# A change to a kernel

A Trainium2 kernel in Tile for eight cores. Each change is traced through the code before it is run; then its result is given, and at the end why.

## The inputs

From the reference program:

~~~python
kernel_name = 'mk_seq_preln_d1_jaxref_r8_780300'
~~~

The reference program's inputs, by name, type and shape, before any split over the cores:

~~~text
L0_attn_x: bfloat16 [1, 1024, 256]
L0_attn_W_q: bfloat16 [256, 256]
L0_attn_W_kv: bfloat16 [256, 256]
L0_attn_W_o: bfloat16 [256, 256]
L0_ffn_ln1_w: bfloat16 [256]
L0_ffn_ln2_w: bfloat16 [256]
L0_ffn_Wq: bfloat16 [256, 256]
L0_ffn_Wk: bfloat16 [256, 256]
L0_ffn_Wv: bfloat16 [256, 256]
L0_ffn_Wo: bfloat16 [256, 256]
L0_ffn_A: bfloat16 [256, 16]
L0_ffn_B: bfloat16 [16, 1024]
L0_ffn_W_in_base: bfloat16 [1024, 256]
L0_ffn_W_up_base: bfloat16 [1024, 256]
L0_ffn_W_down: bfloat16 [256, 1024]
~~~

## The kernel

This version passes the check below.

~~~python
import numpy as np
import ml_dtypes
from concourse import mybir
import concourse.bass as bass
from concourse.replica_groups import CoreAddress, get_dma_mask_from_physical, logical_to_physical_core_id
AF = mybir.ActivationFunctionType
AL = mybir.AluOpType
AX = mybir.AxisListType
BF = mybir.dt.bfloat16
F32 = mybir.dt.float32
EN = mybir.EngineType
NEG = -1.0e30
ONES2 = 1.0019378662109375
ALL8 = ("core_a", "core_b", "hbm")
def input_shard_spec():
    return {"L0_attn_x": (None, ALL8, None)}
def _constants():
    j = np.arange(8)
    d = np.arange(16)
    c = np.cos(2 * np.pi * np.outer(d, j) / 16)
    s = np.sin(2 * np.pi * np.outer(d, j) / 16)
    alt = (-1.0) ** d
    dre, dim = c / 4.0, -s / 4.0
    dim[:, 0] = alt / 4.0
    ga1, ga2, gb = c / 8.0, -c / 8.0, -s / 8.0
    ga1[:, 0] = 1.0 / 16
    ga2[:, 0] = alt / 16
    gb[:, 0] = 0.0
    e8 = np.eye(8)
    dft = np.concatenate([np.kron(e8, dre), np.kron(e8, dim)], 1)
    inv = np.concatenate([np.kron(e8, ga1), np.kron(e8, ga2), np.kron(e8, gb)], 1)
    w = np.array([1.0] + [2.0] * 7)
    ss = np.kron(np.eye(16), np.outer(w, np.ones(8)))
    ident = np.eye(128)
    i = np.arange(128)
    mask = np.where(i[None, :] <= i[:, None], 0.0, NEG)
    def halves(m):
        h = m.reshape(2, 64, 128).transpose(1, 0, 2).reshape(64, 256)
        return np.concatenate([h, h], 0)
    idh, mkh = halves(ident), halves(mask)
    for p in (63, 127):
        idh[p, 128:192], idh[p, 192:256] = 1.0, 0.0
        mkh[p, 192:256] = NEG
    bdm = (i[:, None] // 16 == np.arange(8)[None, :]).astype(float)
    crit = np.concatenate([dft, ident, ss], 1)
    rest = np.concatenate([inv, idh, mkh, bdm], 1)
    cen = np.concatenate([np.eye(256) - 1.0 / 256, np.full((256, 1), 1.0 / 256)], 1)
    sgn = np.concatenate([np.full((256,), -1.0), [1.0]])
    cen = np.concatenate([cen[:128], cen[128:], np.broadcast_to(sgn, (128, 257))], 1)
    before = (np.arange(8)[None, :] < np.arange(8)[:, None]).astype(np.float32)
    before = np.ascontiguousarray(np.broadcast_to(before[:, None, :], (8, 128, 8)))
    return crit.astype(ml_dtypes.bfloat16), rest.astype(ml_dtypes.bfloat16), cen.astype(ml_dtypes.bfloat16), before
def kernel(tc, ins, outs):
    nc = tc.nc
    out = outs[0]
    crit_np, rest_np, cen_np, before_np = _constants()
    crit_d = nc.inline_tensor(crit_np, name="c_crit")
    rest_d = nc.inline_tensor(rest_np, name="c_rest")
    cen_d = nc.inline_tensor(cen_np, name="c_cen")
    before_d = nc.inline_tensor(before_np, name="c_before")
    groups = [list(range(8))]
    mm = nc.tensor.matmul
    with tc.sbuf_pool(name="sb", bufs=1) as sb, tc.psum_pool(name="ps", bufs=1) as ps:
        uid = [0]
        def psum(tag, shape, dt=F32):
            uid[0] += 1
            return ps.tile(shape, dt, name=f"{tag}{uid[0]}", tag=tag, bufs={"nat": 2, "st": 3, "o": 1}[tag])
        def act(o, i, func, **kw):
            nc.scalar.activation(out=o, in_=i, func=func, **kw)
        def evac(eng, o, i):
            if eng == "a":
                act(o, i, AF.Copy)
            else:
                nc.vector.tensor_copy(out=o, in_=i)
        def sbt(name, shape, dt=BF):
            return sb.tile(shape, dt, name=name)
        x_sb = sbt("x_sb", [128, 256])
        crit = sbt("crit", [128, 384])
        rest = sbt("rest", [128, 712])
        cen = sbt("cen", [128, 771])
        wq1 = sbt("wq1", [128, 2, 256])
        wkv1 = sbt("wkv1", [128, 2, 256])
        wo1 = sbt("wo1", [128, 2, 256])
        before = sbt("before", [128, 8], F32)
        lnw = sbt("lnw", [128, 4])
        lnf = sbt("lnf", [128, 4], F32)
        wqk = sbt("wqk", [128, 4, 256])
        wv = sbt("wv", [128, 2, 256])
        woa = sbt("woa", [128, 2, 256])
        amat = sbt("amat", [128, 2, 16])
        bmat = sbt("bmat", [16, 1024])
        win = sbt("win", [128, 8, 256])
        wup = sbt("wup", [128, 8, 256])
        wdn = sbt("wdn", [128, 2, 1024])
        tot_all = sbt("tot_all", [128, 8, 2], F32)
        qk = sbt("qk", [128, 2, 8, 128])
        vall = sbt("vall", [128, 8, 34])
        mod_all = sbt("mod_all", [128, 8, 16])
        out_all = sbt("out_all", [128, 8, 256])
        wz = sbt("wz", [128, 128])
        eps = sbt("eps", [128, 2], F32)
        ones = sbt("ones", [128, 128], F32)
        mxt = [sbt(f"mxt{i}", [128, 3, 128]) for i in range(3)]
        dft, ident, ssw = crit[:, 0:128], crit[:, 128:256], crit[:, 256:384]
        inv = rest[:, 0:192]
        idh = rest[:, 192:448].rearrange("p (a b) -> p a b", a=2)
        mkh = rest[:, 448:704].rearrange("p (a b) -> p a b", a=2)
        bdm = rest[:, 704:712]
        order = tc.manual_schedule(engines={EN.PE, EN.Activation, EN.DVE, EN.Pool, EN.SP})
        coll = tc.collective(
            replica_groups=groups,
            shared_outs=[tot_all[:], qk[:], vall[:], mod_all[:], out_all[:]],
            sems=7,
        )
        with order:
            nc.scalar.preload_act_table_set("natural_log_exp_and_others")
            nc.sync.dma_start(out=x_sb[:], in_=ins["L0_attn_x"][0, :, :])
            nc.sync.dma_start(out=crit[:], in_=crit_d[:, :])
            nc.sync.dma_start(out=wkv1[:], in_=ins["L0_attn_W_kv"][:, :].rearrange("(b p) i -> p b i", p=128))
            nc.sync.dma_start(out=wq1[:], in_=ins["L0_attn_W_q"][:, :].rearrange("(b p) i -> p b i", p=128))
            nc.sync.dma_start(out=wo1[:], in_=ins["L0_attn_W_o"][:, :].rearrange("(b p) i -> p b i", p=128))
            nc.sync.dma_start(out=cen[:], in_=cen_d[:, :])
            nc.sync.dma_start(out=rest[:], in_=rest_d[:, :])
            nc.vector.memset(wz[:].bitcast(F32), 0.0)
            nc.vector.memset(eps[:, 0:1], 1e-5)
            nc.vector.memset(eps[:, 1:2], 1e-11)
            nc.vector.memset(qk[:, 0].rearrange("p a b -> p (a b)").bitcast(F32), 0.0)
            nc.gpsimd.memset(qk[:, 1].rearrange("p a b -> p (a b)").bitcast(F32), ONES2)
            nc.gpsimd.memset(vall[:].rearrange("p a b -> p (a b)").bitcast(F32), ONES2)
            for t in mxt:
                nc.gpsimd.memset(t[:].rearrange("p a b -> p (a b)").bitcast(F32), 0.0)
            nc.vector.memset(ones[:], 1.0)
            for n, key in enumerate(("L0_ffn_Wq", "L0_ffn_Wk")):
                nc.sync.dma_start(out=wqk[:, 2 * n:2 * n + 2, :], in_=ins[key][:, :].rearrange("(b p) i -> p b i", p=128))
            nc.sync.dma_start(out=wv[:], in_=ins["L0_ffn_Wv"][:, :].rearrange("(b p) i -> p b i", p=128))
            nc.sync.dma_start(out=woa[:], in_=ins["L0_ffn_Wo"][:, :].rearrange("(b p) i -> p b i", p=128))
            pid = nc.sync.partition_id()
            nc.sync.dma_start(out=before[:], in_=before_d[bass.ds(pid, 1), :, :].rearrange("a p r -> (a p) r"))
            nc.gpsimd.dma_start(out=amat[:], in_=ins["L0_ffn_A"][:, :].rearrange("(b p) i -> p b i", p=128))
            with nc.allow_non_contiguous_dma(reason="small strided parameter loads"):
                nc.gpsimd.dma_start(out=lnw[:, 0:2], in_=ins["L0_ffn_ln1_w"][:].rearrange("(b p) -> p b", p=128))
                nc.gpsimd.dma_start(out=lnw[:, 2:4], in_=ins["L0_ffn_ln2_w"][:].rearrange("(b p) -> p b", p=128))
            nc.gpsimd.tensor_copy(out=lnf[:], in_=lnw[:])
            nc.gpsimd.dma_start(out=bmat[:], in_=ins["L0_ffn_B"][:, :])
        with coll as cc, tc.manual_schedule(engines={EN.PE, EN.Activation, EN.DVE, EN.Pool, EN.SP}):
            st6 = sbt("st6", [128, 6], F32)
            mv = sbt("mv", [128, 2], F32)
            rs = sbt("rs", [128, 1], F32)
            xl = sbt("xl", [128, 256])
            nc.vector.bn_stats(out=st6[:], in_=x_sb[:])
            nc.vector.bn_aggr(out=mv[:], in_=st6[:])
            act(rs[:], mv[:, 1:2], AF.Ln, bias=eps[:, 0:1])
            act(rs[:], rs[:], AF.Exp, scale=-0.5)
            nc.vector.tensor_scalar(out=xl[:], in0=x_sb[:], scalar1=mv[:, 0:1], scalar2=rs[:], op0=AL.subtract, op1=AL.mult)
            dmean = sbt("dmean", [128, 2, 128])
            nc.gpsimd.tensor_scalar(out=dmean[:, 0], in0=ident, scalar1=mv[:, 0:1], scalar2=None, op0=AL.mult)
            dm32 = sbt("dm32", [128, 128], F32)
            nc.gpsimd.tensor_scalar(out=dm32[:], in0=ident, scalar1=mv[:, 0:1], scalar2=None, op0=AL.mult)
            nc.gpsimd.tensor_tensor(out=dmean[:, 1], in0=dm32[:], in1=dmean[:, 0], op=AL.subtract)
            wf = sbt("wf", [128, 2, 2, 2, 128])
            xt = sbt("xt", [128, 2, 128])
            ob = psum("o", [128, 512])
            def warm(n, dst=None):
                d = psum("st", [128, 128])[:] if dst is None else dst
                for _ in range(n):
                    mm(d, lhsT=wz[:], rhs=wz[:], start=True, stop=True)
            def fold(n, w):
                for ib in range(2):
                    p = psum("st", [128, 2, 128])
                    for o in range(2):
                        mm(p[:, :, 64 * o:64 * o + 64], lhsT=w[:, o, ib * 128:(ib + 1) * 128],
                           rhs=dft.rearrange("p (c f) -> p c f", c=2), start=True, stop=True)
                    evac("ad"[ib], wf[:, n, ib], p[:])
            def spectra(n):
                p = psum("nat", [128, 2, 128])[:]
                for c in range(2):
                    for ib in range(2):
                        mm(p[:, c, :], lhsT=wf[:, n, ib, c, :], rhs=xt[:, ib, :], start=ib == 0, stop=ib == 1)
                sq = sbt(f"sq{n}", [128, 2, 128])
                act(sq[:], p, AF.Square)
                return p, sq
            def norms(n, sq):
                s_p = psum("st", [128, 128])
                for c in range(2):
                    mm(s_p[:], lhsT=ssw, rhs=sq[:, c], start=c == 0, stop=c == 1)
                r = sbt(f"rn{n}", [128, 128], F32)
                act(r[:], s_p[:], AF.Ln)
                act(r[:], r[:], AF.Exp, scale=-0.5)
                return r
            warm(22)
            fold(0, wkv1)
            xt_p = psum("nat", [128, 2, 128], BF)
            for b in range(2):
                nc.tensor.transpose(xt_p[:, b, :], xl[:, b * 128:(b + 1) * 128], ident)
            nc.vector.tensor_copy(out=xt[:], in_=xt_p[:])
            fold(1, wq1)
            spk, sqk = spectra(0)
            spq, sqq = spectra(1)
            rk = norms(0, sqk)
            wot = sbt("wot", [128, 2, 257])
            for vb in range(2):
                p = psum("st", [128, 257])
                for o in range(2):
                    mm(p[:], lhsT=wo1[:, o, vb * 128:(vb + 1) * 128], rhs=cen[:, 257 * o:257 * o + 257], start=o == 0, stop=o == 1)
                nc.vector.tensor_copy(out=wot[:, vb], in_=p[:])
            wof = sbt("wof", [128, 3, 257])
            def wofold(m):
                p = psum("st", [128, 257])
                for vb in range(2):
                    mm(p[64 * vb:64 * vb + 64, :], lhsT=inv[:, 64 * m:64 * m + 64], rhs=wot[:, vb, :], start=True, stop=True)
                return p
            rq = norms(1, sqq)
            kn = sbt("kn", [128, 2, 128], F32)
            tot = sbt("tot", [128, 2], F32)
            for c in range(2):
                nc.vector.tensor_tensor_reduce(out=kn[:, c, :], in0=spk[:, c, :], in1=rk[:], scale=1.0, scalar=0.0,
                                               op0=AL.mult, op1=AL.add, accum_out=tot[:, c:c + 1])
            cc.remote_dma_broadcast_einops(tot_all[:], tot[:], remote_sem=cc.sems[0], repeat="R p c -> S p R c")
            cc.wait_inc(cc.sems[0], 16, acquire=[tot_all[:]])
            nc.vector.memset(win[0:1, 0, 0:1], 0.0)
            src = ins["L0_ffn_W_in_base"][:, :].rearrange("(b p) i -> p b i", p=128)
            for h in range(4):
                nc.sync.dma_start(out=win[:, 2 * h:2 * h + 2, :], in_=src[:, 2 * h:2 * h + 2, :])
            src = ins["L0_ffn_W_up_base"][:, :].rearrange("(b p) i -> p b i", p=128)
            for h in range(4):
                nc.sync.dma_start(out=wup[:, 2 * h:2 * h + 2, :], in_=src[:, 2 * h:2 * h + 2, :])
            src = ins["L0_ffn_W_down"][:, :].rearrange("(b p) i -> p b i", p=128)
            for b in range(2):
                for h in range(2):
                    nc.sync.dma_start(out=wdn[:, b, 512 * h:512 * h + 512], in_=src[:, b, 512 * h:512 * h + 512])
            w0 = wofold(0)
            act(wof[:, 0], w0[:], AF.Copy)
            w1 = wofold(1)
            act(wof[:, 1], w1[:], AF.Copy)
            w2 = wofold(2)
            act(wof[:, 2], w2[:], AF.Copy)
            x1_p = ob[:, 0:257]
            for z in range(2):
                mm(x1_p, lhsT=dmean[:, z], rhs=cen[:, 514:771], start=z == 0, stop=False)
            mm(x1_p[:, 0:256], lhsT=ident, rhs=x_sb[:], start=False, stop=False)
            qn = sbt("qn", [128, 2, 128], F32)
            kc = sbt("kc", [128, 2, 128], F32)
            nc.vector.tensor_tensor(out=qn[:], in0=spq, in1=rq[:, None, :].to_broadcast([128, 2, 128]), op=AL.mult)
            for c in range(2):
                nc.vector.tensor_tensor_scan(out=kc[:, c, :], data0=ones[:], data1=kn[:, c, :], initial=0.0, op0=AL.mult, op1=AL.add)
            wqkt = sbt("wqkt", [128, 2, 2, 2, 128])
            for n in range(2):
                tp = psum("st", [128, 2, 256], BF)
                for ib in range(2):
                    for vb in range(2):
                        nc.tensor.transpose(tp[:, ib, vb * 128:(vb + 1) * 128], wqk[:, 2 * n + vb, ib * 128:(ib + 1) * 128], ident)
                for ib in range(2):
                    evac("a", wqkt[:, n, ib].rearrange("p b (s d) -> p b s d", s=8), tp[:, ib].rearrange("p (s b d) -> p b s d", s=8, b=2))
            wint = sbt("wint", [128, 2, 1024])
            wupt = sbt("wupt", [128, 2, 1024])
            wdnt = sbt("wdnt", [128, 8, 256])
            def wtr(dst, src, ib, hf, eng):
                tp = psum("st", [128, 4, 128], BF)
                for f in range(4):
                    nc.tensor.transpose(tp[:, f, :], src[:, 4 * hf + f, ib * 128:(ib + 1) * 128], ident)
                evac(eng, dst[:, ib, 512 * hf:512 * hf + 512].rearrange("p (f c) -> p f c", f=4), tp[:])
            def wtd(q, eng):
                tp = psum("nat", [128, 4, 256], BF)
                for f in range(4):
                    for o in range(2):
                        fb = 4 * q + f
                        nc.tensor.transpose(tp[:, f, o * 128:(o + 1) * 128], wdn[:, o, fb * 128:(fb + 1) * 128], ident)
                evac(eng, wdnt[:, 4 * q:4 * q + 4, :], tp[:])
            pm = sbt("pm", [128, 2, 8], F32)
            pref = sbt("pref", [128, 2], F32)
            for c in range(2):
                nc.vector.tensor_tensor_reduce(out=pm[:, c, :], in0=tot_all[:, :, c], in1=before[:], scale=1.0, scalar=0.0,
                                               op0=AL.mult, op1=AL.add, accum_out=pref[:, c:c + 1])
            pr = sbt("pr", [128, 2, 2, 128])
            for c in range(2):
                nc.vector.scalar_tensor_tensor(out=pr[:, c], in0=kc[:, c:c + 1, :].to_broadcast([128, 2, 128]), scalar=pref[:, c:c + 1],
                                               in1=qn[:], op0=AL.add, op1=AL.mult)
            terms = [(0, 0, 0), (0, 1, 2), (1, 0, 2), (1, 1, 1)]
            for n, (kcix, qix, m) in enumerate(terms):
                mm(x1_p, lhsT=pr[:, kcix, qix, :], rhs=wof[:, m, :], start=False, stop=n == 3)
            rs2 = sbt("rs2", [128, 3], F32)
            junk = sbt("junk", [128, 256])
            act(junk[:], x1_p[:, 0:256], AF.Square, accum_out=rs2[:, 2:3])
            act(rs2[:, 0:1], rs2[:, 2:3], AF.Ln, scale=(1.0 + 1e-6) / 256, bias=eps[:, 1:2])
            act(rs2[:, 0:1], rs2[:, 0:1], AF.Exp, scale=-0.5)
            wtr(wint, win, 0, 0, "d")
            m_p = psum("st", [128, 2, 16])
            for vb in range(2):
                for o in range(2):
                    mm(m_p[:, vb, :], lhsT=woa[:, o, vb * 128:(vb + 1) * 128], rhs=amat[:, o, :], start=o == 0, stop=o == 1)
            m_sb = sbt("m_sb", [128, 2, 16])
            nc.vector.tensor_copy(out=m_sb[:], in_=m_p[:])
            bd = sbt("bd", [128, 2, 8, 16])
            for vb in range(2):
                nc.gpsimd.tensor_tensor(out=bd[:, vb], in0=m_sb[:, vb:vb + 1, :].to_broadcast([128, 8, 16]),
                                        in1=bdm[:, :, None].to_broadcast([128, 8, 16]), op=AL.mult)
            wtr(wint, win, 0, 1, "d")
            u = sbt("u", [128, 256])
            ut1 = sbt("ut1", [128, 2, 128])
            ut2 = sbt("ut2", [128, 2, 128])
            ut_p = []
            for b in range(2):
                sl = slice(b * 128, (b + 1) * 128)
                nc.vector.tensor_scalar(out=u[:, sl], in0=x1_p[:, sl], scalar1=rs2[:, 0:1], scalar2=None, op0=AL.mult)
                ut_p.append(psum("st", [128, 128], BF))
                nc.tensor.transpose(ut_p[b][:], u[:, sl], ident)
            for b in range(2):
                nc.vector.tensor_scalar(out=ut1[:, b], in0=ut_p[b][:], scalar1=lnf[:, b:b + 1], scalar2=None, op0=AL.mult)
            wvt_p = psum("st", [128, 2, 256])
            for ib in range(2):
                for vb in range(2):
                    mm(wvt_p[:, ib, vb * 128:(vb + 1) * 128], lhsT=wv[:, vb, ib * 128:(ib + 1) * 128],
                       rhs=bd[:, vb].rearrange("p h c -> p (h c)"), start=True, stop=True)
            wvt = sbt("wvt", [128, 2, 256])
            qk_s = [sbt(f"qk_s{b}", [128, 2, 128]) for b in range(2)]
            qk_p = [psum("nat", [128, 2, 128]) for b in range(2)]
            for ib in range(2):
                for b in range(2):
                    for n in range(2):
                        mm(qk_p[b][:, n, :], lhsT=wqkt[:, n, ib, b, :], rhs=ut1[:, ib, :], start=ib == 0 and n == 0, stop=ib == 1 and n == 1)
            for b in range(2):
                evac("da"[b], qk_s[b][:], qk_p[b][:])
            act(wvt[:], wvt_p[:], AF.Copy)
            for b in range(2):
                nc.vector.tensor_scalar(out=ut2[:, b], in0=ut_p[b][:], scalar1=lnf[:, 2 + b:3 + b], scalar2=None, op0=AL.mult)
            wtr(wint, win, 1, 0, "d")
            wtr(wint, win, 1, 1, "d")
            wtr(wupt, wup, 1, 1, "d")
            v_p = psum("st", [128, 256])
            for ib in range(2):
                mm(v_p[:], lhsT=ut1[:, ib, :], rhs=wvt[:, ib, :], start=ib == 0, stop=ib == 1)
            v_s = sbt("v_s", [128, 256])
            act(v_s[:], v_p[:], AF.Copy)
            for b in range(2):
                cc.remote_dma_broadcast_einops(qk[64 * b:64 * b + 16], qk_s[b][:], remote_sem=cc.sems[1], rearrange="R (S d) g t -> S d g R t")
            cc.remote_dma_broadcast_einops(vall[:, :, 1:33], v_s[:], remote_sem=cc.sems[2], rearrange="R t (S f) -> S t R f")
            cc.wait_inc(cc.sems[1], 32, acquire=[qk[:]])
            cc.wait_inc(cc.sems[2], 16, acquire=[vall[:]])
            act(rs2[:, 1:2], rs2[:, 2:3], AF.Ln, scale=1.0 / 256, bias=eps[:, 0:1])
            act(rs2[:, 1:2], rs2[:, 1:2], AF.Exp, scale=-0.5)
            r1 = sbt("r1", [128, 2], F32)
            nc.gpsimd.tensor_scalar(out=r1[:, 0:1], in0=rs2[:, 1:2], scalar1=1.0, scalar2=None, op0=AL.add)
            nc.vector.tensor_copy(out=r1[:, 1:2], in_=x1_p[:, 256:257])
            res = sbt("res", [128, 256], F32)
            wtr(wupt, wup, 0, 1, "d")
            act(res[:], x1_p[:, 0:256], AF.Identity, scale=r1[:, 0:1], bias=r1[:, 1:2])
            units = ((0, 1), (7,), (6,), (5,), (4,), (3,), (2,))
            blocks = [[(j, qt, kt) for j, qt in enumerate(un) for kt in range(qt + 1)] for un in units]
            o_f = ob[:, 0:272].rearrange("p (q c) -> p q c", q=8)
            pt = [sbt(f"pt{i}", [128, 2, 8, 128]) for i in range(3)]
            qm = [sbt(f"qm{i}", [128, 3, 128]) for i in range(3)]
            pts, qms = {}, {}
            od = ob[:, 384:512]
            def rows(h):
                return slice(64 * h, 64 * h + 64)
            def diag(p, r, c, natural):
                ops = []
                for z in range(2):
                    k = slice(64 * z, 64 * z + 64)
                    w, x = (idh[r, z, :], mkh[r, z, k]) if natural else (mkh[r, z, :], idh[r, z, k])
                    ops.append((64, lambda z=z, w=w, x=x: mm(p[:, c + 64 * z:c + 64 * z + 64], lhsT=w, rhs=x, start=False, stop=z == 1)))
                return ops
            def fill(i, h, p):
                r = rows(h)
                ops, red, c = [], [], 0
                for j, qt in enumerate(units[i]):
                    nk, base, k = qt + 1, c, 0
                    while k < nk:
                        n = min(nk - k, 4 - (c // 128) % 4)
                        ops.append((128 * n, lambda c=c, n=n, k=k, qt=qt, nk=nk: mm(
                            p[:, c:c + 128 * n], lhsT=qk[r, 0, qt, :], rhs=qk[r, 1, k:k + n, :], start=True, stop=k + n != nk)))
                        c += 128 * n
                        k += n
                    ops += diag(p, r, c - 128, True)
                    red.append((j, base, c))
                return ops, red
            def NAT(i, h):
                p = psum("nat", [128, 1024])
                ops, red = fill(i, h, p)
                def reduce():
                    for j, c0, c1 in red:
                        nc.vector.tensor_reduce(out=mxt[i % 3][:, j, 32 + 64 * h:33 + 64 * h], in_=p[:, c0:c1], axis=AX.X, op=AL.max, negate=True)
                return ops + [(0, reduce)]
            def NAT2(i):
                p = psum("nat", [128, 2, 512])
                a, red = fill(i, 0, p[:, 0])
                b, _ = fill(i, 1, p[:, 1])
                zipped(a, b)
                for j, c0, c1 in red:
                    nc.vector.tensor_reduce(out=mxt[i % 3][:, j, 32:128:64], in_=p[:, :, c0:c1], axis=AX.X, op=AL.max, negate=True)
            def MT(i):
                p = od.rearrange("p (a b) -> p a b", a=1) if len(units[i]) == 1 else psum("st", [128, 4, 128])
                for j, qt in enumerate(units[i]):
                    mm(p[:, j], lhsT=mxt[i % 3][:, j, :], rhs=ident, start=True, stop=False)
                    mm(p[:, j], lhsT=ident, rhs=qk[:, 0, qt, :], start=False, stop=True)
                n = len(units[i])
                qms[i] = (qm[i % 3][:, 0:n], p[:, 0:n])
            def EV(i, eng="a"):
                evac(eng, *qms[i])
            def ST(i, h, half=None):
                if half is None:
                    return ST(i, h, 0) + ST(i, h, 1)
                bl = blocks[i][4 * half:4 * half + 4]
                if not bl:
                    return []
                p = psum("st", [128, 512])
                pts[i, h, half] = (p[:].rearrange("p (s q) -> p s q", s=4), len(bl))
                return scores(i, h, bl, p)
            def scores(i, h, bl, p):
                r = rows(h)
                ops = []
                for s, (j, qt, kt) in enumerate(bl):
                    ops.append((128, lambda s=s, j=j, qt=qt, kt=kt: mm(p[:, 128 * s:128 * s + 128], lhsT=qk[r, 1, kt, :], rhs=qm[i % 3][r, j, :], start=True, stop=kt != qt)))
                    if kt == qt:
                        ops += diag(p, r, 128 * s, False)
                return ops
            def ST2(i):
                p = psum("nat", [128, 2, 4, 128])
                q = p[:].rearrange("p h s q -> p h (s q)")
                zipped(scores(i, 0, blocks[i], q[:, 0]), scores(i, 1, blocks[i], q[:, 1]))
                n = len(blocks[i])
                act(pt[i % 3][:, :, 0:n, :], p[:, :, 0:n], AF.Exp, scale=0.25)
            def EXP(i, h, half):
                if (i, h, half) in pts:
                    p, n = pts[i, h, half]
                    act(pt[i % 3][:, h, 4 * half:4 * half + n, :], p[:, 0:n], AF.Exp, scale=0.25)
            def zipped(*lists):
                ops, t = [list(x) for x in lists], [0] * len(lists)
                while any(ops):
                    n = min((k for k in range(len(ops)) if ops[k]), key=lambda k: t[k])
                    w, op = ops[n].pop(0)
                    t[n] += w
                    op()
            def PV(i, h):
                for s, (j, qt, kt) in enumerate(blocks[i]):
                    mm(last[:, 17 * h:17 * h + 17] if qt == 2 else o_f[:, qt - (qt > 2), 17 * h:17 * h + 17], lhsT=pt[i % 3][:, h, s, :], rhs=vall[:, kt, 17 * h:17 * h + 17],
                       start=kt == 0, stop=kt == qt)
            run = zipped
            ups = sbt("ups", [128, 8, 128])
            def proj(d, w, hf, stop):
                for fb in range(4):
                    for ib in range(2):
                        c = 512 * hf + 128 * fb
                        mm(d[:, fb, :], lhsT=w[:, ib, c:c + 128], rhs=ut2[:, ib, :],
                           start=fb == 0 and ib == 0, stop=stop and fb == 3 and ib == 1)
            def UP(hf, eng):
                d = psum("st", [128, 4, 128])
                proj(d, wupt, hf, True)
                evac(eng, ups[:, 4 * hf:4 * hf + 4], d[:])
            gate = []
            def GATE(hf):
                gate.append(psum("st", [128, 4, 128]))
                proj(gate[hf], wint, hf, False)
            rl = sbt("rl", [128, 8, 2], F32)
            on = sbt("on", [128, 8, 2, 16], F32)
            md = sbt("md", [128, 8, 16])
            def norm(o, q0, q1, parts):
                nc.vector.reciprocal(out=rl[:, q0:q1], in_=o[:, :, 0:34:33])
                nc.vector.tensor_tensor(out=on[:, q0:q1], in0=o[:, :, 1:33].rearrange("p q (h c) -> p q h c", h=2),
                                        in1=rl[:, q0:q1, :, None].to_broadcast([128, q1 - q0, 2, 16]), op=AL.mult)
                for d, p0, p1 in parts:
                    nc.vector.tensor_tensor(out=md[:, d:d + p1 - p0], in0=on[:, p0:p1, 0], in1=on[:, p0:p1, 1], op=AL.add)
            NAT2(0)
            run(NAT(1, 0))
            wtr(wupt, wup, 0, 0, "a")
            MT(0)
            EV(0)
            run(NAT(1, 1))
            zipped(ST(0, 1), ST(0, 0))
            EXP(0, 1, 0)
            EXP(0, 0, 0)
            run(NAT(2, 0))
            MT(1)
            EV(1)
            run(NAT(2, 1))
            wtr(wupt, wup, 1, 0, "a")
            for i in (1, 2):
                n, t = NAT(i + 2, 0), ST(i, 1)
                if i == 1:
                    run(t[:4])
                    t = t[4:]
                zipped(n, t)
                EXP(i, 1, 0)
                EXP(i, 1, 1)
                if i == 1:
                    PV(0, 1)
                    PV(0, 0)
                if i > 1:
                    PV(i - 1, 0)
                MT(i + 1)
                EV(i + 1)
                zipped(NAT(i + 2, 1), ST(i, 0))
                EXP(i, 0, 0)
                EXP(i, 0, 1)
                PV(i, 1)
            NAT2(5)
            zipped(ST(3, 1), ST(3, 0, 0))
            EXP(3, 1, 0)
            EXP(3, 1, 1)
            PV(2, 0)
            MT(4)
            EV(4)
            NAT2(6)
            EXP(3, 0, 0)
            run(ST(3, 0, 1))
            EXP(3, 0, 1)
            PV(3, 1)
            MT(5)
            EV(5)
            zipped(ST(4, 1, 0), ST(4, 0, 0))
            EXP(4, 1, 0)
            EXP(4, 0, 0)
            PV(3, 0)
            wtd(0, "d")
            MT(6)
            EV(6, "d")
            zipped(ST(4, 1, 1), ST(4, 0, 1))
            EXP(4, 1, 1)
            EXP(4, 0, 1)
            ST2(5)
            UP(0, "d")
            ST2(6)
            PV(4, 1)
            PV(4, 0)
            PV(5, 1)
            PV(5, 0)
            norm(o_f[:, 0:7], 0, 7, ((0, 0, 2), (3, 2, 7)))
            last = psum("st", [128, 34])
            GATE(0)
            PV(6, 1)
            PV(6, 0)
            norm(last[:, None, :], 7, 8, ((2, 7, 8),))
            nc.scalar.preload_act_table_set("silu_and_others")
            cc.remote_dma_broadcast_einops(mod_all[:], md[:], remote_sem=cc.sems[3], rearrange="R p S c -> S p R c")
            cc.wait_inc(cc.sems[3], 16, acquire=[mod_all[:]])
            GATE(1)
            ha_p = psum("nat", [16, 128])
            for ib in range(2):
                mm(ha_p[:], lhsT=amat[:, ib, :], rhs=ut2[:, ib, :], start=ib == 0, stop=ib == 1)
            hat = sbt("hat", [16, 128], F32)
            nc.vector.tensor_scalar(out=hat[:], in0=ha_p[:], scalar1=0.1, scalar2=None, op0=AL.mult)
            UP(1, "a")
            wtd(1, "d")
            mod_p = psum("nat", [16, 2, 512])
            for r in range(8):
                for z in range(2):
                    k = slice(64 * z, 64 * z + 64)
                    mm(mod_p[:, z, 0:64], lhsT=mod_all[k, r, :], rhs=ident[k, k], start=r == 0, stop=r == 7)
            th = sbt("th", [16, 2, 64], F32)
            act(th[:], mod_p[:, :, 0:64], AF.Tanh)
            warm(6, od)
            m2 = sbt("m2", [16, 128])
            nc.vector.tensor_tensor(out=m2[:], in0=th[:].rearrange("p a b -> p (a b)"), in1=hat[:], op=AL.mult)
            gs = sbt("gs", [128, 8, 128])
            gu = sbt("gu", [128, 8, 128])
            y_p = ob[:, 0:256]
            for fb in range(8):
                mm(gate[fb // 4][:, fb % 4, :], lhsT=bmat[:, fb * 128:(fb + 1) * 128], rhs=m2[:], start=False, stop=fb % 4 == 3)
            warm(8, od)
            for k in range(4):
                sl = slice(2 * k, 2 * k + 2)
                act(gs[:, sl], gate[k // 2][:, 2 * (k % 2):2 * (k % 2) + 2], AF.Silu)
                nc.vector.tensor_tensor(out=gu[:, sl], in0=gs[:, sl], in1=ups[:, sl], op=AL.mult)
                for fb in range(2 * k, 2 * k + 2):
                    mm(y_p, lhsT=gu[:, fb, :], rhs=wdnt[:, fb, :], start=fb == 0, stop=fb == 7)
            y = sbt("y", [128, 256])
            nc.vector.tensor_tensor(out=y[:], in0=y_p, in1=res[:], op=AL.add)
            parts = ((1, 3), (3, 6), (6, 8))
            for arm in tc.SwitchCoreId([EN.Pool, EN.SP]):
                rank = arm.logical % 8
                me = logical_to_physical_core_id(arm.logical, arm.node_id_4)
                root = logical_to_physical_core_id(arm.logical - rank, arm.node_id_4)
                dst = CoreAddress.from_physical(root)
                mask = get_dma_mask_from_physical(me, root)
                if rank == 0:
                    rows8 = out[0, :, :].rearrange("(r p) f -> p r f", r=8, p=128)
                    nc.sync.dma_start(out=rows8[:, 0, :], in_=y[:])
                    for n, (r0, r1) in enumerate(parts):
                        total = 0
                        for r in range(r0, r1):
                            src = logical_to_physical_core_id(arm.logical + r, arm.node_id_4)
                            total += bin(get_dma_mask_from_physical(src, root)).count("1")
                        cc.wait_inc(cc.sems[4 + n], total, acquire=[out_all[:, r0:r1, :]])
                        nc.sync.dma_start(out=rows8[:, r0:r1, :], in_=out_all[:, r0:r1, :])
                else:
                    part = next(n for n, (r0, r1) in enumerate(parts) if r0 <= rank < r1)
                    cc.remote_dma(out_all[:, rank, :], y[:], remote_sem=cc.sems[4 + part], pid=dst.pnc, routing_id=dst.rid, dma_engine_mask=mask)
~~~

## The check

Each version is built for the chip and then run in the instruction-level simulator with its race detector on. The run must end, and the outputs must be finite and agree with the reference within bounds. A version can fail by a data race, a semaphore race, a deadlock, NaN or inf, wrong values, a read of memory that it has not written, or a refusal by the build. The simulator fills memory that was never written with NaN and refuses most reads of bytes that still belong to an earlier tile. Tile gives a tile its slot at its first write; tiles of one tag take their slots in the order in which the code first writes them, while other ready work may be reordered; a deadlock over slots is found when the kernel is built.

## Change 1, to the kernel above

~~~diff
--- before.py
+++ after.py
@@ -140,8 +140,6 @@
             with nc.allow_non_contiguous_dma(reason="small strided parameter loads"):
                 nc.gpsimd.dma_start(out=lnw[:, 0:2], in_=ins["L0_ffn_ln1_w"][:].rearrange("(b p) -> p b", p=128))
                 nc.gpsimd.dma_start(out=lnw[:, 2:4], in_=ins["L0_ffn_ln2_w"][:].rearrange("(b p) -> p b", p=128))
-            nc.gpsimd.tensor_copy(out=lnf[:], in_=lnw[:])
-            nc.gpsimd.dma_start(out=bmat[:], in_=ins["L0_ffn_B"][:, :])
         with coll as cc, tc.manual_schedule(engines={EN.PE, EN.Activation, EN.DVE, EN.Pool, EN.SP}):
             st6 = sbt("st6", [128, 6], F32)
             mv = sbt("mv", [128, 2], F32)
@@ -196,13 +194,15 @@
             fold(1, wq1)
             spk, sqk = spectra(0)
             spq, sqq = spectra(1)
-            rk = norms(0, sqk)
             wot = sbt("wot", [128, 2, 257])
-            for vb in range(2):
+            def wotr(vb):
                 p = psum("st", [128, 257])
                 for o in range(2):
                     mm(p[:], lhsT=wo1[:, o, vb * 128:(vb + 1) * 128], rhs=cen[:, 257 * o:257 * o + 257], start=o == 0, stop=o == 1)
                 nc.vector.tensor_copy(out=wot[:, vb], in_=p[:])
+            wotr(0)
+            rk = norms(0, sqk)
+            wotr(1)
             wof = sbt("wof", [128, 3, 257])
             def wofold(m):
                 p = psum("st", [128, 257])
@@ -217,6 +217,8 @@
                                                op0=AL.mult, op1=AL.add, accum_out=tot[:, c:c + 1])
             cc.remote_dma_broadcast_einops(tot_all[:], tot[:], remote_sem=cc.sems[0], repeat="R p c -> S p R c")
             cc.wait_inc(cc.sems[0], 16, acquire=[tot_all[:]])
+            nc.gpsimd.tensor_copy(out=lnf[:], in_=lnw[:])
+            nc.gpsimd.dma_start(out=bmat[:], in_=ins["L0_ffn_B"][:, :])
             nc.vector.memset(win[0:1, 0, 0:1], 0.0)
             src = ins["L0_ffn_W_in_base"][:, :].rearrange("(b p) i -> p b i", p=128)
             for h in range(4):
@@ -240,9 +242,11 @@
             mm(x1_p[:, 0:256], lhsT=ident, rhs=x_sb[:], start=False, stop=False)
             qn = sbt("qn", [128, 2, 128], F32)
             kc = sbt("kc", [128, 2, 128], F32)
+            def scan(c):
+                nc.vector.tensor_tensor_scan(out=kc[:, c, :], data0=ones[:], data1=kn[:, c, :], initial=0.0, op0=AL.mult, op1=AL.add)
+            scan(0)
             nc.vector.tensor_tensor(out=qn[:], in0=spq, in1=rq[:, None, :].to_broadcast([128, 2, 128]), op=AL.mult)
-            for c in range(2):
-                nc.vector.tensor_tensor_scan(out=kc[:, c, :], data0=ones[:], data1=kn[:, c, :], initial=0.0, op0=AL.mult, op1=AL.add)
+            scan(1)
             wqkt = sbt("wqkt", [128, 2, 2, 2, 128])
             for n in range(2):
                 tp = psum("st", [128, 2, 256], BF)
@@ -294,7 +298,6 @@
             for vb in range(2):
                 nc.gpsimd.tensor_tensor(out=bd[:, vb], in0=m_sb[:, vb:vb + 1, :].to_broadcast([128, 8, 16]),
                                         in1=bdm[:, :, None].to_broadcast([128, 8, 16]), op=AL.mult)
-            wtr(wint, win, 0, 1, "d")
             u = sbt("u", [128, 256])
             ut1 = sbt("ut1", [128, 2, 128])
             ut2 = sbt("ut2", [128, 2, 128])
~~~

### Trace

1. Hunks, in order.
 - Hunk 1 drops the `lnf` copy and the `bmat` load from the `with order:` block.
 - Hunk 2 turns the `wot` loop into `wotr(vb)` and issues `wotr(0)`, `norms(0, sqk)`, `wotr(1)`. It touches tag "st" (3 slots), `wot` and `rk`.
 - Hunk 3 puts the `lnf` copy and the `bmat` load after `cc.wait_inc(cc.sems[0], 16, ...)`.
 - Hunk 4 defines `scan(c)` and issues `scan(0)`, the `qn` product, `scan(1)` on DVE.
 - Hunk 5 removes one call, `wtr(wint, win, 0, 1, "d")`, placed after the `bd` products. It touches "st" and `wint`.

2. Hunks 1 and 3: are `lnf` and `bmat` still written before they are read? `lnf` is first read in `scalar1=lnf[:, b:b + 1]` for `ut1`, later in program order than the new `nc.gpsimd.tensor_copy(out=lnf[:], in_=lnw[:])`. `bmat` is first read by the gate matmul `lhsT=bmat[:, fb * 128:(fb + 1) * 128]`, near the end. `lnw` is still loaded in the earlier block. Tile derives these dependencies, so both moves are in order. Both operands of the copy are SBUF, which GpSimd may access.

3. Could the Pool queue now stick? The next Pool compute is `bd`, which needs `m_sb`. Neither the copy nor the load needs anything that `bd` or later code produces; each needs only `lnw` or a DRAM input. Should the wait on `cc.sems[0]` hold Pool, it is met by broadcasts of `tot`, which needs `spk`, `rk` and `kn`. None of those reads `lnf` or `bmat`, so no cycle forms.

4. Hunk 2, slots. "st" order is now the `wotr(0)` tile [128,257], `s_p` [128,128], the `wotr(1)` tile, then `s_p` for `rq`. Each has a reader issued directly after its matmuls: a DVE copy, an ACT `Ln`, a DVE copy, an ACT `Ln`. With three slots the fourth tile takes the slot of `wotr(0)`, freed by a copy already in the DVE queue. 257 fp32 is 1028 bytes, inside a bank. `wot` keeps both halves `wot[:, 0]` and `wot[:, 1]` written before `wofold(0)`. The name `rk` is bound before `in1=rk[:]`.

5. Hunk 4. `scan(0)` reads `kn[:, 0, :]` and `ones`; both are written earlier. `qn` reads `spq` and `rq`, also earlier. `scan(1)` fills `kc[:, 1, :]`. The `pr` loop, first reader of `kc` and `qn`, comes after all three. Each output slice is written once, as before, so only the order of independent DVE work differs.

6. Hunk 5, slots first. "st" order there becomes `wtr(wint, win, 0, 0)`, `m_p`, `ut_p[0]`, `ut_p[1]`, `wvt_p`. In slots: A, B, C, then A once the `wint` evacuation is done, then B once the `m_sb` copy is done. `ut_p[0]` and `ut_p[1]` stay held until the `ut2` writes; the next "st" tile after `wvt_p` reuses B after `act(wvt[:], wvt_p[:], AF.Copy)`, which waits only on PE work already issued. No deadlock arises.

7. Hunk 5, data. Which bytes did the removed call write? In `wtr`, the destination is `dst[:, ib, 512 * hf:512 * hf + 512]`, so ib=0, hf=1 is `wint[:, 0, 512:1024]`. The remaining `wtr(wint, ...)` calls are (0,0), writing `wint[:, 0, 0:512]`; (1,0), writing `wint[:, 1, 0:512]`; (1,1), writing `wint[:, 1, 512:1024]`. The four `wtr(wupt, ...)` calls, (1,1), (0,1), (0,0) and (1,0), write another tile. No memset touches `wint`, and no added line of the diff restores the call.

8. Who reads that quarter? `GATE(hf)` calls `proj(gate[hf], wintw, hf, False)` with `wint` as `w`. For GATE(0), c runs 0, 128, 256, 384: columns written. For GATE(1), c = 512 + 128·fb. The first trip, fb=0 and ib=0, takes `lhsT=w[:, 0, 512:640]`, unwritten; ib=1 takes `w[:, 1, 512:640]`, written. The last trip, fb=3, takes `w[:, 0, 896:1024]`, unwritten again. All four ib=0 matmuls read bytes nothing has written. (The call quoted above reads `proj(gate[hf], wint, hf, False)`; the "wintw" spelling is a slip.)

9. What follows on the chip's side? `wint` comes from the pool's `sb.tile` under its own name with bufs=1, so its slot was not prefilled by an earlier use of that tag. The contraction spans all 128 partitions, so NaN would spread to every column of `gate[1]`, then through Silu, `gu` for fb 4 to 7, and `y_p`, to `out`. The unwritten read precedes all of that and happens on every schedule.

10. Weighing: hunks 1 to 4 are dependency-preserving reorderings. Hunk 5 deletes the only producer of a quarter of the gate weight, and GATE(1) reads it unconditionally. The forecast is a read of never-written SBUF at the first matmul of GATE(1); NaN in the output is the next likeliest label.

Verdict before the run: it reads memory that it has not written, or goes out of bounds (chance of passing: 2 in 100).

### Result

The version read memory that it had not written, or went out of bounds.

~~~text
concourse.bass_interp.WorkerFailure: Worker process crashed during simulation: 1 (exit code 1), 2 (exit code 1), 3 (exit code 1), 4 (exit code 1), 5 (exit code 1), 6 (exit code 1), 7 (exit code 1), 8 (exit code 1)
Worker 1 raised RuntimeError: Attempt to read data for sbuf tensor wint_317 (id: 54) accessed memory that's uninitialized
(The other workers' errors are in this exception's `raised`, and on stderr.)
~~~

## Trying a fix

Steps 7 and 8 found this fault: the message's `wint_317` is `wint`, whose part `wint[:, 0, 512:1024]` lost its only writer in hunk 5, and all eight workers run that code. The call returns beside the other late `wint` transposes, clear of the path to `u`.

~~~diff
--- before.py
+++ after.py
@@ -327,4 +327,5 @@
             for b in range(2):
                 nc.vector.tensor_scalar(out=ut2[:, b], in0=ut_p[b][:], scalar1=lnf[:, 2 + b:3 + b], scalar2=None, op0=AL.mult)
+            wtr(wint, win, 0, 1, "d")
             wtr(wint, win, 1, 0, "d")
             wtr(wint, win, 1, 1, "d")
~~~

All four quarters of `wint` are now written before `GATE(1)` reads them. The added "st" tile may have to wait for `ut_p[0]`, `ut_p[1]` or `wvt_p`; their last readers are already issued on DVE and ACT and need nothing later, so three slots suffice without a deadlock. No SBUF is added. A fault hidden in the moved `lnf`, `bmat` or `wotr` lines remains possible but unlikely, since their dependencies are tracked. Chance of passing: 94 in 100.

The patched version passed the check.

The pass confirms that the missing quarter of `wint` was the fault that stopped the run and that the reorderings kept from the change pass together; no run tested any of them alone, and the patched version was not run on a chip. The patch cures the fault. It gives up only the full removal: the transposes and their DVE copy now stand before `v_p`. The kernel before the change passes with the call in its old place, after the `bd` products; that place was not run together with the reorderings. Not every place before `GATE(1)` would serve, since a place where three "st" tiles are held by later work could deadlock over slots.

## Why change 1 failed

The deciding rule is that every byte an ordinary matmul reads as weights must have been written before. It is the checker's rule, and the missing write is plain in the code. Before the change, the call after the `bd` products supplied this quarter.

A chip would be harmed too: by the code, leftover SBUF bytes would serve as gate weights for half the contraction of `fb` 4 to 7, and the output would be wrong (not run).

The trace in hindsight. Steps 7 and 8 decided it, by listing the quarters still written and recounting the columns that `GATE(1)` reads.

Step 9 is false where it asks "What follows on the chip's side?" and answers that "NaN would spread": NaN is the simulator's fill, while a chip would read leftover bytes. The spread to `fb` 4 to 7 is counted correctly.

Step 6 rests on a guess where the next "st" tile "reuses B": the slot choice is not printed. Step 8's "wintw" is corrected there.

The failing run does not fully test the reorderings in steps 2 to 5, since the missing write stopped it. The patched version keeps them and passed.

To carry over. When a change removes or moves one of the calls that fill a tile in parts, list the index ranges written before each read and compare them with the range that it reads.
